# Residual row stores and gathers around the expert stage: store order on the sync queue and gather lookahead on GpSimd

A Trainium2 kernel in raw Bass, reviewed for correctness before it was run.

## The reference

~~~python
import numpy as np
import jax
import jax.numpy as jnp
def _softmax(x, axis=-1):
    return jax.nn.softmax(x, axis=axis)
def _gelu(x):
    return jax.nn.gelu(x, approximate=True)
def _silu(x):
    return jax.nn.silu(x)
def _sigmoid(x):
    return jax.nn.sigmoid(x)
def _layernorm(x, axis=-1, eps=1e-05):
    m = jnp.mean(x, axis=axis, keepdims=True)
    v = jnp.var(x, axis=axis, keepdims=True)
    return (x - m) / jnp.sqrt(v + eps)
def _scatter_add(tgt, idx, src, axis=0):
    return tgt.at[idx].add(src)
def _segment_sum(src, seg, n):
    return jax.ops.segment_sum(src, seg, n)
kernel_name = 'mk_gps_d1_gnn_r8_674c07'
def setup_inputs(seed: int=0):
    np.random.seed(seed)
    _w = jnp.asarray
    def _rec_inputs():
        import jax
        import jax.numpy as jnp
        _gk = jax.random.key(seed)
        x = -0.0002117 + 1 * jax.random.normal(jax.random.fold_in(_gk, 1), (1250, 512), jnp.float32)
        src = jax.random.randint(jax.random.fold_in(_gk, 2), (20000,), 0, 1250, jnp.int32)
        dst = jax.random.randint(jax.random.fold_in(_gk, 3), (20000,), 0, 1250, jnp.int32)
        _o = jnp.argsort(dst, stable=True)
        src = src[_o]
        dst = dst[_o]
        return (x, src, dst)
    x, src, dst = _rec_inputs()
    def _L0_gnn_setup():
        import jax, jax.numpy as jnp
        import numpy as np
        N = 6250
        DIM = 512
        E = 18750
        key = jax.random.key(seed)
        k_x, k_src, k_dst, k_w, k_b = jax.random.split(key, 5)
        x = jax.random.normal(k_x, (N, DIM), dtype=jnp.float32)
        src = jax.random.randint(k_src, (E,), 0, N)
        dst = jax.random.randint(k_dst, (E,), 0, N)
        edge_index = jnp.stack([src, dst], axis=0)
        bound = 1.0 / np.sqrt(DIM)
        W = jax.random.uniform(k_w, (DIM, DIM), minval=-bound, maxval=bound, dtype=jnp.float32)
        b = jax.random.uniform(k_b, (DIM,), minval=-bound, maxval=bound, dtype=jnp.float32)
        alpha = jnp.float32(0.5)
        return {'x': x, 'edge_index': edge_index, 'num_nodes': N, 'alpha': alpha, 'W': W, 'b': b}
    _L0_gnn_all = _L0_gnn_setup()
    _L0_gnn_in = {k: v for k, v in _L0_gnn_all.items() if k in ('alpha', 'W', 'b')}
    del _L0_gnn_all
    def _L0_mix_setup():
        import jax, jax.numpy as jnp
        import numpy as np
        import math
        B, N, DIM = (4, 512, 512)
        HEADS, DH, NBF = (8, 64, 256)
        MLP_H = DIM * 2
        def layernorm(x, g, b, eps=1e-05):
            mu = jnp.mean(x, axis=-1, keepdims=True)
            var = jnp.mean(jnp.square(x - mu), axis=-1, keepdims=True)
            return (x - mu) * jax.lax.rsqrt(var + eps) * g + b
        def softmax_kernel(x, pmat):
            xp = jnp.einsum('bhnd,df->bhnf', x, pmat)
            xp = xp - jnp.max(xp, axis=-1, keepdims=True)
            return jnp.exp(xp) / math.sqrt(pmat.shape[-1])
        key = jax.random.key(seed)
        ks = jax.random.split(key, 8)
        s = lambda d: 1.0 / math.sqrt(d)
        return {'x': jax.random.normal(ks[0], (B, N, DIM), jnp.float32), 'Wqkv': jax.random.normal(ks[1], (DIM, 3 * HEADS * DH), jnp.float32) * s(DIM), 'bqkv': jnp.zeros((3 * HEADS * DH,), jnp.float32), 'Pmat': jax.random.normal(ks[2], (DH, NBF), jnp.float32), 'Wproj': jax.random.normal(ks[3], (HEADS * DH, DIM), jnp.float32) * s(HEADS * DH), 'bproj': jnp.zeros((DIM,), jnp.float32), 'W1': jax.random.normal(ks[4], (DIM, MLP_H), jnp.float32) * s(DIM), 'b1': jnp.zeros((MLP_H,), jnp.float32), 'W2': jax.random.normal(ks[5], (MLP_H, DIM), jnp.float32) * s(MLP_H), 'b2': jnp.zeros((DIM,), jnp.float32), 'g1': jnp.ones((DIM,), jnp.float32), 'be1': jnp.zeros((DIM,), jnp.float32), 'g2': jnp.ones((DIM,), jnp.float32), 'be2': jnp.zeros((DIM,), jnp.float32)}
    _L0_mix_all = _L0_mix_setup()
    _L0_mix_in = {k: v for k, v in _L0_mix_all.items() if k in ('Wqkv', 'bqkv', 'Pmat', 'Wproj', 'bproj', 'W1', 'b1', 'W2', 'b2', 'g1', 'be1', 'g2', 'be2')}
    del _L0_mix_all
    def _L0_ffn_setup():
        import jax, jax.numpy as jnp
        import numpy as np
        BINS = jnp.array([-1.5, -1.0, -0.5, 0.0, 0.5, 1.0, 1.5], dtype=jnp.float32)
        N_BINS = BINS.shape[0] + 1
        INDEX = 0
        key = jax.random.key(seed)
        k1, k2 = jax.random.split(key)
        x = jax.random.normal(k1, (8, 512, 512), dtype=jnp.float32)
        W = jax.random.normal(k2, (N_BINS, 512, 512), dtype=jnp.float32) * 0.02
        return {'x': x, 'W': W}
    _L0_ffn_all = _L0_ffn_setup()
    _L0_ffn_in = {k: v for k, v in _L0_ffn_all.items() if k in ('W',)}
    del _L0_ffn_all
    return {'x': x, 'src': src, 'dst': dst, 'L0_gnn_alpha': _L0_gnn_in['alpha'], 'L0_gnn_W': _L0_gnn_in['W'], 'L0_gnn_b': _L0_gnn_in['b'], 'L0_mix_Wqkv': _L0_mix_in['Wqkv'], 'L0_mix_bqkv': _L0_mix_in['bqkv'], 'L0_mix_Pmat': _L0_mix_in['Pmat'], 'L0_mix_Wproj': _L0_mix_in['Wproj'], 'L0_mix_bproj': _L0_mix_in['bproj'], 'L0_mix_W1': _L0_mix_in['W1'], 'L0_mix_b1': _L0_mix_in['b1'], 'L0_mix_W2': _L0_mix_in['W2'], 'L0_mix_b2': _L0_mix_in['b2'], 'L0_mix_g1': _L0_mix_in['g1'], 'L0_mix_be1': _L0_mix_in['be1'], 'L0_mix_g2': _L0_mix_in['g2'], 'L0_mix_be2': _L0_mix_in['be2'], 'L0_ffn_W': _L0_ffn_in['W']}
def reference(x, src, dst, L0_gnn_alpha, L0_gnn_W, L0_gnn_b, L0_mix_Wqkv, L0_mix_bqkv, L0_mix_Pmat, L0_mix_Wproj, L0_mix_bproj, L0_mix_W1, L0_mix_b1, L0_mix_W2, L0_mix_b2, L0_mix_g1, L0_mix_be1, L0_mix_g2, L0_mix_be2, L0_ffn_W):
    import jax
    import jax.numpy as jnp
    def _L0_gnn_ref(x, edge_index, num_nodes, alpha, W, b):
        import jax, jax.numpy as jnp
        import numpy as np
        N = 6250
        DIM = 512
        E = 18750
        src = edge_index[0]
        dst = edge_index[1]
        agg = jax.ops.segment_sum(x[src], dst, num_segments=num_nodes)
        deg = jax.ops.segment_sum(jnp.ones_like(dst, dtype=x.dtype), dst, num_segments=num_nodes)
        deg = jnp.maximum(deg, 1.0)
        agg = agg / deg[:, None]
        return x + alpha * (agg @ W.T + b)
    def _L0_mix_ref(x, Wqkv, bqkv, Pmat, Wproj, bproj, W1, b1, W2, b2, g1, be1, g2, be2):
        import jax, jax.numpy as jnp
        import numpy as np
        import math
        B, N, DIM = (4, 512, 512)
        HEADS, DH, NBF = (8, 64, 256)
        MLP_H = DIM * 2
        def layernorm(x, g, b, eps=1e-05):
            mu = jnp.mean(x, axis=-1, keepdims=True)
            var = jnp.mean(jnp.square(x - mu), axis=-1, keepdims=True)
            return (x - mu) * jax.lax.rsqrt(var + eps) * g + b
        def softmax_kernel(x, pmat):
            xp = jnp.einsum('bhnd,df->bhnf', x, pmat)
            xp = xp - jnp.max(xp, axis=-1, keepdims=True)
            return jnp.exp(xp) / math.sqrt(pmat.shape[-1])
        b, n, d = x.shape
        h = layernorm(x, g1, be1)
        qkv = h @ Wqkv + bqkv
        q, k, v = jnp.split(qkv, 3, axis=-1)
        to_heads = lambda t: t.reshape(b, n, HEADS, DH).transpose(0, 2, 1, 3)
        q, k, v = (to_heads(q), to_heads(k), to_heads(v))
        q_prime = softmax_kernel(q, Pmat)
        k_prime = softmax_kernel(k, Pmat)
        kv = jnp.einsum('bhnf,bhne->bhfe', k_prime, v)
        k_sum = jnp.sum(k_prime, axis=2) + 1e-06
        z = 1.0 / jnp.einsum('bhnf,bhf->bhn', q_prime, k_sum)[..., None]
        attn = jnp.einsum('bhnf,bhfe->bhne', q_prime, kv) * z
        attn = attn.transpose(0, 2, 1, 3).reshape(b, n, HEADS * DH)
        x = x + attn @ Wproj + bproj
        h2 = layernorm(x, g2, be2)
        mlp = jax.nn.gelu(h2 @ W1 + b1, approximate=False) @ W2 + b2
        return x + mlp
    def _L0_ffn_ref(x, W):
        import jax, jax.numpy as jnp
        import numpy as np
        BINS = jnp.array([-1.5, -1.0, -0.5, 0.0, 0.5, 1.0, 1.5], dtype=jnp.float32)
        N_BINS = BINS.shape[0] + 1
        INDEX = 0
        y = x[..., INDEX]
        mem = jnp.sum(y[..., None] > BINS, axis=-1)
        B, T, D = x.shape
        xf = x.reshape(B * T, D)
        memf = mem.reshape(B * T)
        out = jnp.zeros((B * T, W.shape[-1]), dtype=x.dtype)
        for k in range(N_BINS):
            sel = (memf == k)[:, None].astype(x.dtype)
            out = out + sel * (xf @ W[k])
        return out.reshape(B, T, W.shape[-1])
    edge_index = jnp.stack([src, dst])
    xn = _layernorm(x, axis=-1)
    x = x + _L0_gnn_ref(xn, edge_index, 1250, L0_gnn_alpha, L0_gnn_W, L0_gnn_b) + _L0_mix_ref(xn[None], L0_mix_Wqkv, L0_mix_bqkv, L0_mix_Pmat, L0_mix_Wproj, L0_mix_bproj, L0_mix_W1, L0_mix_b1, L0_mix_W2, L0_mix_b2, L0_mix_g1, L0_mix_be1, L0_mix_g2, L0_mix_be2)[0]
    x = x + _L0_ffn_ref(_layernorm(x, axis=-1)[None], L0_ffn_W)[0]
    return x
_drawn_inputs = setup_inputs
def setup_inputs(seed=0):
    import zlib
    import numpy as np
    out = dict(_drawn_inputs(seed))
    spreads = {'L0_mix_bqkv': (0.0, 0.1),
     'L0_mix_bproj': (0.0, 0.1),
     'L0_mix_b1': (0.0, 0.1),
     'L0_mix_b2': (0.0, 0.1),
     'L0_mix_g1': (1.0, 0.2),
     'L0_mix_be1': (0.0, 0.1),
     'L0_mix_g2': (1.0, 0.2),
     'L0_mix_be2': (0.0, 0.1)}
    factors = {'L0_gnn_b': 3.013}
    for name, (base, spread) in spreads.items():
        noise = np.random.default_rng([zlib.crc32(name.encode()), seed]).standard_normal(out[name].shape)
        drawn = base * np.exp(spread * noise) if base else spread * noise
        out[name] = jnp.asarray(drawn.astype(out[name].dtype))
    for name, factor in factors.items():
        out[name] = (out[name] * factor).astype(out[name].dtype)
    return out
~~~

## The kernel before

This version passed the check below.

Parts that the change does not touch are left out, as marked.

~~~python
from contextlib import ExitStack, nullcontext
import concourse.bass as bass
from concourse import mybir
F32 = mybir.dt.float32
F16 = mybir.dt.float16
BF16 = mybir.dt.bfloat16
I32 = mybir.dt.int32
F32R = mybir.dt.float32r
ALU = mybir.AluOpType
ACT = mybir.ActivationFunctionType
AX = mybir.AxisListType.X
EPS = 1e-5
KSUM_EPS = 1e-6
BINS = [-1.5, -1.0, -0.5, 0.0, 0.5, 1.0, 1.5]
def up(n):
    return (n + 31) // 32 * 32
def row_broadcast(row, n):
    return bass.AP(tensor=row.tensor, offset=row.offset, ap=[[0, n]] + [list(d) for d in row.ap])
class PsumPlan:
    def __init__(self):
        self.order, self.uses, self.next = {}, [0] * 8, 0
    def add(self, key, banks=tuple(range(8))):
# ... lines 23 to 28 left out
def build(nc, x, src, dst, alpha, gW, gb, Wqkv, bqkv, Pm, Wp, bp, W1, b1, W2, b2, g1, be1, g2, be2, FW, out):
    N, D = x.shape
    E = src.shape[0]
    T = 125
    NT = N // T
    EH = 4
    ER = E // (EH * T)
    C = D // 128
    DH, NF = Pm.shape
    H = D // DH
    PAIRS = H // 2
    M = W1.shape[1]
    MC = M // 128
    NB = len(BINS) + 1
    ST = 128
    SLOT_TILES = (N + NB * (ST - 1)) // ST
    SURE_TILES = (N + ST - 1) // ST
    GROUPS = [(0, 4), (4, 4), (8, 2)]
    CH = [(t * T, n * T) for t, n in GROUPS]
    NW = N + 2
    assert N == NT * T and E == ER * EH * T and DH == 64 and NF == 256 and CH[-1][0] + CH[-1][1] == N
    FC = NF // 128
    MAX_ROWS = 4096 // (EH * T)
# ... lines 52 to 98 left out
    for n in range(4):
# ... lines 100 to 102 left out
        if n >= 1:
            for t in tiles(n - 1):
                plan.add(("down", t))
        if n < 3:
            for m in range(MC):
# ... lines 108 to 160 left out
    eqT = at("eqT", [128, 2 * FC, N], F32, o_hn)
    acc = at("acc", [T, NT, D], F32, o_acc)
    ering = at("ering", [T, 4, 2 * NF], F32, o_ring)
    ohs = at("ohs", [T, EH, NW], BF16, o_ring)
# ... lines 165 to 169 left out
    AT = at("AT", [T, NT, N], F32, o_hT)
# ... lines 171 to 177 left out
    W_END = o_w + 4 * C * M * 4
    GC = CH[0][1]
# ... lines 180 to 189 left out
    assert o_qk + (SLOT_TILES + 2) * D * 4 <= o_hn
    res = at("res", [ST, SLOT_TILES, D], F32, o_hn)
    assert SLOT_TILES * D <= 2 * NT * D and o_acc == o_hn + NT * D * 4
    def small(name, shape, dtype):
# ... lines 194 to 272 left out
    d_xn = nc.dram_tensor("xn_kept", (T, NT * D), F32, kind="Internal").ap()
    d_acc = nc.dram_tensor("acc_kept", (T, NT * D), F32, kind="Internal").ap()
    d_den = nc.dram_tensor("den_scratch", (PAIRS, 2 * N), F32, kind="Internal").ap()
    d_z = nc.dram_tensor("z_scratch", (PAIRS, 2 * N), F32, kind="Internal").ap()
    d_y = nc.dram_tensor("y_rows", (N + 1, D), F32, kind="Internal").ap()
    d_res = nc.dram_tensor("residual_rows", (N + 1, D), F32, kind="Internal").ap()
    with ExitStack() as ctx:
        P = [ctx.enter_context(nc.psum_tensor(f"bank{i}", [128, 512], F32)) for i in range(8)]
        def sem(name):
            return ctx.enter_context(nc.semaphore(name))
# ... lines 283 to 285 left out
        ld = {k: sem("ld_" + k) for k in ("edges", "x", "gw", "bias", "pm", "wqk", "wv", "wp", "w1", "w2", "fw",
                                          "xn_out", "acc_out", "xn", "acc", "den", "dent", "z", "zb")}
        rows_out = {k: sem(k + "_rows_out") for k in ("y", "res", "zero")}
        ld_ys = [sem(f"ld_ys{i}") for i in range(SLOT_TILES)]
        ld_res = [sem(f"ld_res{i}") for i in range(SLOT_TILES)]
        out_written = sem("out_written")
        consts = sem("consts")
# ... lines 293 to 324 left out
        w_high = sem("w_high")
        w_low = sem("w_low")
        h2_split = sem("h2_split")
        g_split = sem("g_split")
        boh_ready = sem("boh_ready")
        slots_ready = sem("slots_ready")
        inv_ready = sem("inv_ready")
        block = ctx.enter_context(nc.Block())
        def filled(eng, key):
            place_, bank, _ = plan.order[key]
            if key[0] in ffn_filled:
                eng.wait_ge(ffn_filled[key[0]], key[1] + 1)
            else:
                eng.wait_ge(psum_filled, place_ + 1)
            return P[bank]
        def slot_tiles(eng):
            eng.wait_ge(slots_ready, 1)
            return eng.value_load(exr[0:1, SLOT_TILES:SLOT_TILES + 1], min_val=SURE_TILES, max_val=SLOT_TILES)
        def if_used(eng, s, used):
            return eng.If(used > s) if s >= SURE_TILES else nullcontext()
        def read_out(ins, key):
            ins.then_inc(bank_read[plan.order[key][1]], 1)
        def evacuated(eng, key):
            _, bank, before = plan.order[key]
            eng.wait_ge(bank_read[bank], before + 1)
        @block.sync
        def _(sp):
            sp.dma_start(edi[:, 0, :], dst.rearrange("(a e) -> a e", a=ER)).then_inc(ld["edges"], 16)
            sp.dma_start(edi[:, 1, :], src.rearrange("(a e) -> a e", a=ER)).then_inc(ld["edges"], 16)
            sp.dma_start(acc[:, :, :], x.rearrange("(t p) d -> p t d", p=T)).then_inc(ld["x"], 16)
            sp.dma_start(alc[:, :], row_broadcast(alpha, T)).then_inc(ld["bias"], 16)
            for tile, row in ((gbb, gb), (bvb, bqkv[2 * D:3 * D]), (bpb, bp), (b2b, b2)):
                sp.dma_start(tile[:, :], row_broadcast(row, T)).then_inc(ld["bias"], 16)
            for tile, row in ((g1c, g1), (be1c, be1), (g2c, g2), (be2c, be2), (bqkc, bqkv[0:2 * D]), (b1c, b1)):
                sp.dma_start(tile[:, :], row.rearrange("(c p) -> p c", p=128),
                             allow_slow_non_contiguous=True).then_inc(ld["bias"], 16)
            sp.dma_start(gws[:, :, :], gW.rearrange("(c p) d -> p c d", p=128)).then_inc(ld["gw"], 16)
            for i in range(2):
                sp.dma_start(pms[DH * i:DH * i + DH, :], Pm).then_inc(ld["pm"], 16)
            sp.dma_start(wvs[:, :, :], Wqkv[:, 2 * D:3 * D].rearrange("(c p) n -> p c n", p=128)).then_inc(ld["wv"], 16)
            sp.wait_ge(zeros_ready, 1)
            for rows in (d_y, d_res):
                sp.dma_start(rows[N:N + 1, :], zb[0:1, 0:D]).then_inc(rows_out["zero"], 16)
            filled(sp, ("agg", 2, C - 1))
            sp.dma_start(wqk[:, :, :], Wqkv[:, 0:2 * D].rearrange("(c p) n -> p c n", p=128)).then_inc(ld["wqk"], 16)
            sp.wait_ge(x_whole, NT)
            sp.dma_start(d_xn, xn[:, :, :].rearrange("p t d -> p (t d)")).then_inc(ld["xn_out"], 16)
            evacuated(sp, ("gnn", NT - 1))
            sp.dma_start(d_acc, acc[:, :, :].rearrange("p t d -> p (t d)")).then_inc(ld["acc_out"], 16)
            for p in range(PAIRS):
                if p == PAIRS - 2:
                    filled(sp, ("qk", p + 1, 2, 1))
                    sp.dma_start(xn[:, :, :].rearrange("p t d -> p (t d)"), d_xn).then_inc(ld["xn"], 16)
                    sp.dma_start(acc[:, :, :].rearrange("p t d -> p (t d)"), d_acc).then_inc(ld["acc"], 16)
                if p == PAIRS - 1:
                    filled(sp, ("kv", p, 1))
                    sp.dma_start(wps[:, :, :], Wp.rearrange("(c p) n -> p c n", p=128)).then_inc(ld["wp"], 16)
                if p == PAIRS - 2:
                    sp.dma_start(w1s[:, :].rearrange("p (c n) -> p c n", n=M),
                                 W1.rearrange("(c p) n -> p c n", p=128)).then_inc(ld["w1"], 16)
                evacuated(sp, ("att", p, 1, 2))
                sp.dma_start(d_den[p:p + 1, :], den[0:1, :]).then_inc(ld["den"], 16)
                sp.wait_ge(ld["den"], 16 * (p + 1))
                sp.dma_start(zt[:, :], d_den[p, :].rearrange("(q j) -> q j", q=T)).then_inc(ld["dent"], 16)
                sp.wait_ge(z_ready, p + 1)
                sp.dma_start(d_z[p, :].rearrange("(q j) -> q j", q=T), zr[:, :]).then_inc(ld["z"], 16)
                sp.wait_ge(ld["z"], 16 * (p + 1))
                if p:
                    sp.wait_ge(attn_ready, p)
                for i in range(2):
                    sp.dma_start(zb[DH * i:DH * i + DH, :],
                                 row_broadcast(d_z[p, i * N:(i + 1) * N], DH)).then_inc(ld["zb"], 16)
            sp.dma_start(w2s[:, :].rearrange("p (c n) -> p c n", n=D),
                         W2.rearrange("(c p) n -> p c n", p=128)).then_inc(ld["w2"], 16)
            sp.wait_ge(acc_x2, NT)
            sp.wait_ge(normed, 3 * NT)
            fwv = FW.rearrange("k (c p) n -> p (k c) n", p=128)
            fws = fw[:, :].rearrange("p (k n) -> p k n", n=D)
            sp.dma_start(fws[:, 0:2 * C, :], fwv[:, 0:2 * C, :]).then_inc(ld["fw"], 16)
            filled(sp, ("up", 2, MC - 1))
            for k in range(2, 6):
                sp.dma_start(fws[:, k * C:(k + 1) * C, :], fwv[:, k * C:(k + 1) * C, :]).then_inc(ld["fw"], 16)
            for g, (t0_, tn) in enumerate(GROUPS):
                def rows(d):
                    return d[t0_ * T:(t0_ + tn) * T, :].rearrange("(t p) d -> p t d", p=T)
                sp.wait_ge(normed, 3 * NT + t0_ + tn)
                sp.dma_start(rows(d_y), hn[:, t0_:t0_ + tn, :]).then_inc(rows_out["y"], 16)
                sp.dma_start(rows(d_res), acc[:, t0_:t0_ + tn, :]).then_inc(rows_out["res"], 16)
            filled(sp, ("down", NT - 1))
            for k in range(6, NB):
                sp.dma_start(fws[:, k * C:(k + 1) * C, :], fwv[:, k * C:(k + 1) * C, :]).then_inc(ld["fw"], 16)
        @block.gpsimd
        def _(gp):
            chain = [0]
            def link(ins):
                chain[0] += 1
                ins.then_inc(pool, 1)
                gp.wait_ge(pool, chain[0])
            nc.gpsimd.memset(ident[:, :], 0.0)
            nc.gpsimd.memset(onesb[:, :], 1.0)
            nc.gpsimd.memset(lower[:, :, :], 1.0)
            link(nc.gpsimd.memset(trib[:, :], 0.0))
            nc.gpsimd.affine_select(out=ident[:, :], in_=ident[:, :], compare_op=ALU.not_equal, fill=1.0, base=0,
                                    pattern=[[-1, 128]], channel_multiplier=1)
            nc.gpsimd.affine_select(out=trib[:, :], in_=trib[:, :], compare_op=ALU.is_ge, fill=1.0, base=0,
                                    pattern=[[-1, 128]], channel_multiplier=1)
            nc.gpsimd.affine_select(out=lower[:, :, :], in_=lower[:, :, :], compare_op=ALU.is_gt, fill=0.0, base=0,
                                    pattern=[[1, NB], [-1, NB]], channel_multiplier=0)
            nc.gpsimd.memset(ones[:, :], 1.0)
            small_ok = {"allow_small_or_imprecise_dtypes": True}
            nc.gpsimd.iota(krow[:, :], pattern=[[1, NB]], base=0, channel_multiplier=0, **small_ok)
            nc.gpsimd.iota(many[:, :, :], pattern=[[ST, NT], [0, NB]], base=0, channel_multiplier=0, **small_ok)
            nc.gpsimd.iota(iota[:, :], pattern=[[1, NW]], base=0, channel_multiplier=0, **small_ok)
            nc.gpsimd.iota(jrow[:, :], pattern=[[1, SLOT_TILES]], base=0, channel_multiplier=0, **small_ok)
            nc.gpsimd.iota(arow_e[:, 0, :], pattern=[[1, ER]], base=1, channel_multiplier=0, **small_ok)
            nc.gpsimd.iota(arow_e[:, 1, :], pattern=[[-1, ER]], base=ER, channel_multiplier=0, **small_ok)
            nc.gpsimd.iota(tval[:, :], pattern=[[-1, NT]], base=NT, channel_multiplier=0, **small_ok)
            nc.gpsimd.iota(prow[:, :], pattern=[[1, 1]], base=0, channel_multiplier=1, **small_ok)
            nc.gpsimd.iota(starts[:, :], pattern=[[ST, SLOT_TILES - 1]], base=ST, channel_multiplier=0, **small_ok)
            nc.gpsimd.iota(t0[:, 0:1], pattern=[[1, 1]], base=0, channel_multiplier=T, **small_ok)
            nc.gpsimd.iota(t0[:, 1:2], pattern=[[1, 1]], base=T - 1, channel_multiplier=T, **small_ok)
            link(nc.gpsimd.memset(kse[:, :], 0.0))
            link(nc.gpsimd.memset(kse[DH:DH + 1, :], NF * KSUM_EPS / 16))
            nc.gpsimd.memset(half[:, :], -0.5).then_inc(consts, 1)
            def rstd_by_sums(n, links):
                gp.wait_ge(summed, n)
                if n > 1:
                    gp.wait_ge(normed, NT * (n - 1))
                nc.gpsimd.tensor_scalar(nmean[:, :], sums[:, :], -1.0 / D, None, ALU.mult).then_inc(mean_ready, 1)
                gp.wait_ge(squared, n)
                link(nc.gpsimd.tensor_scalar(tmp[:, :], sqs[:, :], 1.0 / D, EPS, ALU.mult, ALU.add))
                link(nc.gpsimd.tensor_tensor(rstd[:, :], tmp[:, :], half[:, :], ALU.pow))
                nc.gpsimd.tensor_tensor(nmr[:, :], nmean[:, :], rstd[:, :], ALU.mult).then_inc(rstd_ready, 3)
            def rstd_by_stats(n, g):
                t0_, tn = GROUPS[g]
                s_ = slice(t0_, t0_ + tn)
                gp.wait_ge(stats, 3 * (n - 3) + g + 1)
                gp.wait_ge(normed, NT * (n - 1))
                nc.gpsimd.tensor_scalar(nmean[:, s_], mv[:, s_, 0], -1.0, None, ALU.mult)
                link(nc.gpsimd.tensor_scalar(tmp[:, s_], mv[:, s_, 1], EPS, None, ALU.add))
                link(nc.gpsimd.tensor_tensor(rstd[:, s_], tmp[:, s_], half[:, s_], ALU.pow))
                nc.gpsimd.tensor_tensor(nmr[:, s_], nmean[:, s_], rstd[:, s_], ALU.mult).then_inc(rstd_ready, 1)
            rstd_by_sums(1, link)
            rstd_by_sums(2, link)
            gp.wait_ge(ld["bias"], 16 * 11)
            link(nc.gpsimd.tensor_scalar(gbb[:, :], gbb[:, :], alc[:, 0:1], None, ALU.mult))
            for t in range(NT):
                link(nc.gpsimd.tensor_tensor(acc[:, t, :], acc[:, t, :], xn[:, t, :], ALU.add))
                add_b = nc.gpsimd.tensor_tensor(acc[:, t, :], acc[:, t, :], gbb[:, :], ALU.add)
            add_b.then_inc(acc_pre, 1)
            gp.wait_ge(x_high, 1)
            nc.gpsimd.tensor_tensor(xl[:, :, :], xn[:, :, :], xh[:, :, :].bitcast(F32), ALU.subtract).then_inc(x_low, 1)
            def split(whole, high, low):
                link(nc.gpsimd.tensor_copy(high, whole))
                return nc.gpsimd.tensor_tensor(low, whole, high.bitcast(F32), ALU.subtract)
            gp.wait_ge(ld["pm"], 32)
            split(pms[:, :], pmh[:, :], pml[:, :]).then_inc(p_split, 1)
            gp.wait_ge(ld["wv"], 16)
            filled(gp, ("A", NT - 1, 2))
            split(wvs[:, :, :], wvh[:, :, :], wvl[:, :, :]).then_inc(wv_split, 1)
            filled(gp, ("agg", 2, C - 1))
            for t in range(NT):
                nc.gpsimd.tensor_tensor(xn[:, t, :], xl[:, t, :].bitcast(F32), xh[:, t, :].bitcast(F32),
                                        ALU.add).then_inc(x_whole, 1)
            gp.wait_ge(ld["wqk"], 16)
            gp.wait_ge(ld["acc_out"], 16)
            split(wqk[:, :, :], wqkh[:, :, :], wqkl[:, :, :]).then_inc(wqk_split, 1)
            gp.wait_ge(ld["xn"], 16)
            for t in range(NT):
                add_b = nc.gpsimd.tensor_tensor(xn[:, t, :], xn[:, t, :], bpb[:, :], ALU.add)
            add_b.then_inc(xnb_ready, 1)
            gp.wait_ge(w_high, 1)
            nc.gpsimd.tensor_tensor(w1l[:, :], w1s[:, :], w1h[:, :].bitcast(F32), ALU.subtract).then_inc(w_low, 1)
            gp.wait_ge(ld["acc"], 16)
            for g in range(3):
                rstd_by_stats(3, g)
            for t in range(NT):
                if t == 2:
                    gp.wait_ge(w_high, 2)
                    nc.gpsimd.tensor_tensor(w2l[:, :], w2s[:, :], w2h[:, :].bitcast(F32),
                                            ALU.subtract).then_inc(w_low, 1)
                evacuated(gp, ("proj", t))
                link(nc.gpsimd.tensor_tensor(acc[:, t, :], acc[:, t, :], xn[:, t, :], ALU.add))
                nc.gpsimd.tensor_tensor(acc[:, t, :], acc[:, t, :], b2b[:, :], ALU.add).then_inc(acc_x2, 1)
            for g in range(3):
                rstd_by_stats(4, g)
            evacuated(gp, "tokens")
            gp.wait_ge(rows_out["zero"], 32)
            gp.wait_ge(rows_out["y"], 16 * 3)
            gp.wait_ge(rows_out["res"], 16 * 3)
            used = slot_tiles(gp)
            def fetch(rows, to, s, signal):
                with if_used(gp, s, used):
                    gp.indirect_dma_start(out=to[:, s, :], out_offset=None, in_=rows,
                                          in_offset=bass.IndirectOffsetOnAxis(ap=token[:, s:s + 1], axis=0)
                                          ).then_inc(signal[s], 16)
            ahead = 4
            for s in range(ahead):
                fetch(d_y, ys, s, ld_ys)
            for s in range(SLOT_TILES):
                if s + ahead < SLOT_TILES:
                    fetch(d_y, ys, s + ahead, ld_ys)
                fetch(d_res, res, s, ld_res)
                with if_used(gp, s, used):
                    evacuated(gp, ("ffn", s))
                    gp.indirect_dma_start(out=out, out_offset=bass.IndirectOffsetOnAxis(ap=token[:, s:s + 1], axis=0),
                                          in_=res[:, s, :], in_offset=None, bounds_check=N - 1, oob_is_err=False
                                          ).then_inc(out_written, 16)
            for s in range(SURE_TILES - 1, SLOT_TILES):
                with if_used(gp, s, used):
                    gp.wait_ge(out_written, 16 * (s + 1))
        @block.scalar
        def _(sc):
            def normalise(rows, to, n, g):
                sc.wait_ge(rstd_ready, 3 * (n - 1) + g + 1)
                for t in tiles(g):
                    nc.scalar.activation(to[:, t, :], rows[:, t, :], ACT.Identity, scale=rstd[:, t:t + 1],
                                         bias=nmr[:, t:t + 1]).then_inc(normed, 1)
            def square_rows(rows, to, n):
                sc.wait_ge(mean_ready, n)
                for t in range(NT):
                    ins = nc.scalar.activation(to[:, t, :], rows[:, t, :], ACT.Square, bias=nmean[:, t:t + 1],
                                               accum_out=sqs[:, t:t + 1])
                ins.then_inc(squared, 1)
            def sum_rows(rows, to, n):
                if n > 1:
                    sc.wait_ge(normed, NT * (n - 1))
                for t in range(NT):
                    ins = nc.scalar.activation(to[:, t, :], rows[:, t, :], ACT.Identity, accum_out=sums[:, t:t + 1])
                ins.then_inc(summed, 1)
            def counts_by_src(t):
                for j, (s0, sn) in enumerate(GROUPS):
                    bank = filled(sc, ("AT", t, j))
                    read_out(nc.scalar.copy(AT[:, s0:s0 + sn, t * T:(t + 1) * T],
                                            bank[0:T, 0:sn * T].rearrange("p (s d) -> p s d", d=T)), ("AT", t, j))
            sc.wait_ge(ld["x"], 16)
            sum_rows(acc, xn, 1)
            square_rows(acc, xn, 1)
            for t in range(NT):
                if t >= 2:
                    filled(sc, ("AT", t - 2, 2))
                for j, (c0, cn) in enumerate(CH):
                    bank = filled(sc, ("A", t, j))
                    read_out(nc.scalar.activation(arow[:, t % 2, c0:c0 + cn], bank[0:T, 0:cn], ACT.Identity,
                                                  accum_out=deg3[:, t, j:j + 1]), ("A", t, j))
                if t >= 1:
                    counts_by_src(t - 1)
                if t == 0:
                    for g in range(3):
                        normalise(acc, xn, 1, g)
                if t == 1:
                    sum_rows(xn, hn, 2)
                if t == 2:
                    square_rows(xn, hn, 2)
                if t == 3:
                    sc.wait_ge(squared, 2)
                    nc.scalar.copy(xh[:, :, :], xn[:, :, :]).then_inc(x_high, 1)
            counts_by_src(NT - 1)
            for k in range(C):
                bank = filled(sc, ("gWT", k))
                read_out(nc.scalar.copy(gwT[:, k, :], bank[:, :]), ("gWT", k))
            evacuated(sc, ("AT", NT - 1, 2))
            for n, (c0, cn) in enumerate(CH):
                for s in range(NT):
                    if n:
                        sc.wait_ge(at_low, NT * (n - 1) + s + 1)
                    if n and s < NT - 1:
                        sc.wait_ge(at_used, (NT - 1) * (n - 1) + s + 1)
                    elif n:
                        filled(sc, ("agg", n - 1, C - 1))
                    nc.scalar.copy(ath[:, s, 0:cn], AT[:, s, c0:c0 + cn]).then_inc(at_high, 1)
            for g in range(3):
                sc.wait_ge(x_whole, tiles(g)[-1] + 1)
                normalise(xn, hn, 2, g)
            filled(sc, ("gnn", NT - 1))
            sc.wait_ge(ld["bias"], 16 * 11)
            sc.wait_ge(ld["xn_out"], 16)
            for j, (c0, cn) in enumerate(CH):
                for c in range(C):
                    bank = filled(sc, ("hT", c, j))
                    nc.scalar.activation(hTh[:, c, c0:c0 + cn], bank[:, 0:cn], ACT.Identity,
                                         scale=g1c[:, c:c + 1], bias=be1c[:, c:c + 1])
                    read_out(nc.scalar.activation(hTf[:, c, c0:c0 + cn], bank[:, 0:cn], ACT.Identity,
                                                  scale=g1c[:, c:c + 1], bias=be1c[:, c:c + 1]), ("hT", c, j))
            def round_qk(p):
                for n, w in qk_groups:
                    c0, cn = CH[n]
                    bank = filled(sc, ("qk", p, n, w))
# ... lines 613 to 658 left out
            for n, (c0, cn) in enumerate(CH):
                if n:
                    filled(sc, ("down", GROUPS[n][0] - 1))
                for m in range(MC):
                    bank = filled(sc, ("up", n, m))
# ... lines 664 to 667 left out
            for g in range(3):
                normalise(acc, hn, 4, g)
            used = slot_tiles(sc)
            for s in range(SLOT_TILES):
# ... lines 672 to 677 left out
        def _(ve):
            chain = [0]
            def link(ins):
                chain[0] += 1
                ins.then_inc(dve, 1)
                ve.wait_ge(dve, chain[0])
            def statistics(rows, g):
                for t in tiles(g):
                    ins = nc.vector.bn_stats(st[:, t, :], rows[:, t, :])
                link(ins)
                for t in tiles(g):
# ... lines 689 to 705 left out
            read_out(nc.vector.tensor_scalar(rrow[:, 1, :], bank[0:NT, ER:2 * ER], t0[:, 0:1], None, ALU.is_ge),
                     "edge_range")
            evacuated(ve, "edge_range")
            link(nc.vector.tensor_tensor(rrow[:, 2, :], rrow[:, 0, :], rrow[:, 1, :], ALU.mult))
            nc.vector.tensor_tensor(rrow[:, 3, :], rrow[:, 2, :], arow_e[:, 0, :], ALU.mult)
# ... lines 711 to 720 left out
            ve.wait_ge(bounds_ready, 1)
            evacuated(ve, "edge_cols")
            turn = ve.alloc_register("dve_turn")
            ve.reg_mov(turn, 0)
# ... lines 725 to 735 left out
            def gnn_rows(t):
                bank = filled(ve, ("gnn", t))
                read_out(nc.vector.scalar_tensor_tensor(out=acc[:, t, :], in0=bank[0:T, :], scalar=coef[:, t:t + 1],
                                                        in1=acc[:, t, :], op0=ALU.mult, op1=ALU.add), ("gnn", t))
            evacuated(ve, ("A", NT - 1, 2))
            link(nc.vector.reduce_sum(deg[:, :], deg3[:, :, :], AX))
            link(nc.vector.tensor_scalar(deg[:, :], deg[:, :], 1.0, None, ALU.max))
# ... lines 743 to 767 left out
            for j, (c0, cn) in enumerate(CH):
                for c in range(C):
                    evacuated(ve, ("hT", c, j))
                    nc.vector.tensor_tensor(hTl[:, c, c0:c0 + cn], hTf[:, c, c0:c0 + cn],
                                            hTh[:, c, c0:c0 + cn].bitcast(F32), ALU.subtract).then_inc(h_split, 1)
# ... lines 773 to 799 left out
            for p in range(PAIRS):
                for t in range(NT):
                    for w, name in enumerate(("kf", "qf")):
                        g = 2 * (p * NT + t) + w
                        bank = filled(ve, (name, p, t))
                        if g >= 4:
                            q = g - 4
                            evacuated(ve, (("kf", "qf")[q % 2], q // 2 // NT, q // 2 % NT))
                        nc.vector.tensor_reduce(out=nmax[:, g % 4, :],
                                                in_=bank[0:T, :].rearrange("p (i f) -> p i f", i=2), op=ALU.max,
# ... lines 810 to 832 left out
            for g in range(3):
                for t in tiles(g):
                    bank = filled(ve, ("proj", t))
                    read_out(nc.vector.tensor_tensor(xn[:, t, :], bank[0:T, :], xn[:, t, :], ALU.add), ("proj", t))
                evacuated(ve, ("proj", tiles(g)[-1]))
                statistics(xn, g)
            def second_rest(g):
                _, cn = CH[g]
                for c in range(C):
                    evacuated(ve, ("h2T", c, g))
                    nc.vector.tensor_tensor(h2l[:, c, 0:cn], h2f[:, c, 0:cn], h2h[:, c, 0:cn].bitcast(F32),
                                            ALU.subtract).then_inc(h2_split, 1)
# ... lines 845 to 847 left out
            for n, (c0, cn) in enumerate(CH):
                for m in range(MC):
                    evacuated(ve, ("up", n, m))
                    link(nc.vector.tensor_copy(gh[:, m, 0:cn], gf[:, m, 0:cn]))
                    nc.vector.tensor_tensor(gl[:, m, 0:cn], gf[:, m, 0:cn], gh[:, m, 0:cn].bitcast(F32),
# ... lines 853 to 855 left out
                for t in tiles(n):
                    ve.wait_ge(acc_x2, t + 1)
                    bank = filled(ve, ("down", t))
                    read_out(nc.vector.tensor_tensor(acc[:, t, :], bank[0:T, :], acc[:, t, :], ALU.add),
                             ("down", t))
                evacuated(ve, ("down", tiles(n)[-1]))
                statistics(acc, n)
            ve.wait_ge(normed, 4 * NT)
            for j, edge in enumerate(BINS):
# ... lines 865 to 879 left out
            read_out(nc.vector.tensor_tensor(pr[:, :, :], bank[0:T, 0:NT * NB].rearrange("p (t k) -> p t k", k=NB),
                                             ctl[:, 1, 0:NB].unsqueeze(1).to_broadcast([T, NT, NB]), ALU.add), "rank")
            evacuated(ve, "rank")
            link(nc.vector.tensor_tensor(pr[:, :, :], pr[:, :, :], boh[:, :, :], ALU.mult))
            link(nc.vector.reduce_sum(posf[:, :], pr[:, :, :], AX))
# ... lines 885 to 909 left out
            for s in range(SLOT_TILES):
                with if_used(ve, s, used):
                    bank = filled(ve, ("ffn", s))
                    ve.wait_ge(ld_res[s], 16)
                    read_out(nc.vector.tensor_tensor(res[:, s, :], bank[:, :], res[:, s, :], ALU.add), ("ffn", s))
        @block.tensor
        def _(pe):
# ... lines 917 to 925 left out
            def split_product(out_, high_low, start=True, stop=True):
# ... lines 927 to 931 left out
                return ins
            def transposes(key, blocks, rows, cols, signal=psum_filled):
                bank = begin(key)
                for n, block_ in enumerate(blocks):
                    ins = nc.tensor.transpose(bank[0:cols, n * rows:(n + 1) * rows], block_, ident[0:rows, 0:rows])
                ins.then_inc(signal, 1)
            pe.wait_ge(consts, 1)
# ... lines 939 to 943 left out
            pe.wait_ge(bounds_ready, 1)
            first, last, turn, used, rows, large = (pe.alloc_register(f"pe_{k}") for k in
                                                    ("first", "last", "turn", "used", "rows", "large"))
            pe.reg_mov(large, 0)
            pe.reg_mov(turn, 0)
# ... lines 949 to 958 left out
            for t in range(NT):
                banks = [begin(("A", t, j)) for j in range(3)]
                pe.reg_load(first, bounds[t:t + 1, 0:1])
                pe.reg_load(last, bounds[t:t + 1, 1:2])
                pe.reg_sub(rows, last, first)
                many_rows = pe.snap(rows, min_val=0, max_val=ER)
                with pe.If(many_rows > MAX_ROWS - 1):
                    pe.reg_mov(large, 1)
# ... lines 967 to 974 left out
                if t >= 1:
                    for j, (s0, sn) in enumerate(GROUPS):
                        for jj in range(3):
                            evacuated(pe, ("A", t - 1, jj))
                        transposes(("AT", t - 1, j), [arow[:, (t - 1) % 2, s * T:(s + 1) * T]
                                                      for s in range(s0, s0 + sn)], T, T)
            for jj in range(3):
                evacuated(pe, ("A", NT - 1, jj))
            for j, (s0, sn) in enumerate(GROUPS):
                transposes(("AT", NT - 1, j), [arow[:, (NT - 1) % 2, s * T:(s + 1) * T]
# ... lines 985 to 988 left out
            for j in range(3):
                for t in (NT - 2, NT - 1):
                    evacuated(pe, ("AT", t, j))
            pe.wait_ge(x_low, 1)
            for n in range(4):
# ... lines 994 to 1016 left out
                for k in range(C):
                    evacuated(pe, ("gWT", k))
                    evacuated(pe, ("agg", n - 1, k))
                for t in tiles(n - 1):
                    bank = begin(("gnn", t))
# ... lines 1022 to 1047 left out
            for p in range(PAIRS):
                kvb = [begin(("kv", p, i)) for i in range(2)]
                def sum_and_transpose(t):
                    evacuated(pe, ("kf", p, t))
                    for i in range(2):
                        ins = nc.tensor.matmul(kvb[i][0:DH + 1, 0:NF], v65[:, t, 2 * p + i, :],
                                               ering[:, 2 * (t % 2), i * NF:(i + 1) * NF],
                                               start=(t == 0), stop=(t == NT - 1))
                        if t == NT - 1:
                            ins.then_inc(psum_filled, 1)
                    evacuated(pe, ("qf", p, t))
                    transposes(("qT", p, t), [ering[:, 2 * (t % 2) + 1, f * 128:(f + 1) * 128]
                                              for f in range(2 * FC)], T, 128)
                for t in range(NT):
                    for n, w in qk_groups:
                        if t == GROUPS[n][0]:
                            evacuated(pe, ("qk", p, n, w))
                    for w, name in ((1, "kf"), (0, "qf")):
                        bank = begin((name, p, t))
# ... lines 1067 to 1075 left out
                for i in range(2):
                    evacuated(pe, ("kv", p, i))
                transposes(("kvT", p), [kvT[:, i, f * 128:(f + 1) * 128] for i in range(2) for f in range(FC)],
                           DH + 1, 128)
                evacuated(pe, ("kvT", p))
                evacuated(pe, ("qT", p, NT - 1))
                for i in range(2):
                    for n, (c0, cn) in enumerate(CH):
# ... lines 1084 to 1101 left out
            for n in range(4):
# ... lines 1103 to 1107 left out
                if n >= 1:
                    pe.wait_ge(w_low, 2)
                    for t in tiles(n - 1):
                        r = slice((t - GROUPS[n - 1][0]) * T, (t - GROUPS[n - 1][0] + 1) * T)
                        bank = begin(("down", t))
                        for m in range(MC):
                            if t == GROUPS[n - 1][0]:
# ... lines 1115 to 1157 left out
            for s in range(SLOT_TILES):
                if s + 1 < SLOT_TILES:
                    transpose_slots(s + 1)
                with if_used(pe, s, used):
                    evacuated(pe, ("yT", s))
                    pe.reg_load(expert, exr[0:1, s:s + 1])
                    e = pe.snap(expert, min_val=0, max_val=NB - 1)
# ... lines 1165 to 1167 left out
_INS = ['x', 'src', 'dst', 'L0_gnn_alpha', 'L0_gnn_W', 'L0_gnn_b', 'L0_mix_Wqkv', 'L0_mix_bqkv', 'L0_mix_Pmat',
        'L0_mix_Wproj', 'L0_mix_bproj', 'L0_mix_W1', 'L0_mix_b1', 'L0_mix_W2', 'L0_mix_b2', 'L0_mix_g1', 'L0_mix_be1',
        'L0_mix_g2', 'L0_mix_be2', 'L0_ffn_W']
def kernel(**inputs):
# ... lines 1172 to 1176 left out
    for name in _INS:
# ... lines 1178 to 1181 left out
        args.append(nc.dram_tensor("in_" + name, a.shape, mybir.dt.from_np(a.dtype), kind="ExternalInput").ap())
    out = nc.dram_tensor("out", arrays["in_x"].shape, F32, kind="ExternalOutput").ap()
# ... lines 1184 to 1187 left out
~~~

## The change

The residual rows in `acc` are final once the second MLP product has been added, before the last layer norm has run. The sync queue therefore stores each group to `d_res` once that add is done, without waiting for that group's norm, and stores the normalised rows to `d_y` afterwards. On GpSimd the first gathers of `d_y` no longer wait for the residual stores. Residual gathers now run two slot tiles ahead of the tile being finished, with the `d_y` lookahead trimmed from four to three, so that the final add waits less for its residual.

~~~diff
--- before.py
+++ after.py
@@ -406,11 +406,12 @@
                 sp.dma_start(fws[:, k * C:(k + 1) * C, :], fwv[:, k * C:(k + 1) * C, :]).then_inc(ld["fw"], 16)
             for g, (t0_, tn) in enumerate(GROUPS):
                 def rows(d):
                     return d[t0_ * T:(t0_ + tn) * T, :].rearrange("(t p) d -> p t d", p=T)
+                evacuated(sp, ("down", t0_ + tn - 1))
+                sp.dma_start(rows(d_res), acc[:, t0_:t0_ + tn, :]).then_inc(rows_out["res"], 16)
                 sp.wait_ge(normed, 3 * NT + t0_ + tn)
                 sp.dma_start(rows(d_y), hn[:, t0_:t0_ + tn, :]).then_inc(rows_out["y"], 16)
-                sp.dma_start(rows(d_res), acc[:, t0_:t0_ + tn, :]).then_inc(rows_out["res"], 16)
             filled(sp, ("down", NT - 1))
             for k in range(6, NB):
                 sp.dma_start(fws[:, k * C:(k + 1) * C, :], fwv[:, k * C:(k + 1) * C, :]).then_inc(ld["fw"], 16)
         @block.gpsimd
@@ -510,22 +511,25 @@
                 rstd_by_stats(4, g)
             evacuated(gp, "tokens")
             gp.wait_ge(rows_out["zero"], 32)
             gp.wait_ge(rows_out["y"], 16 * 3)
-            gp.wait_ge(rows_out["res"], 16 * 3)
             used = slot_tiles(gp)
             def fetch(rows, to, s, signal):
                 with if_used(gp, s, used):
                     gp.indirect_dma_start(out=to[:, s, :], out_offset=None, in_=rows,
                                           in_offset=bass.IndirectOffsetOnAxis(ap=token[:, s:s + 1], axis=0)
                                           ).then_inc(signal[s], 16)
-            ahead = 4
+            ahead = 3
             for s in range(ahead):
                 fetch(d_y, ys, s, ld_ys)
+            gp.wait_ge(rows_out["res"], 16 * 3)
+            for s in range(ahead - 1):
+                fetch(d_res, res, s, ld_res)
             for s in range(SLOT_TILES):
                 if s + ahead < SLOT_TILES:
                     fetch(d_y, ys, s + ahead, ld_ys)
-                fetch(d_res, res, s, ld_res)
+                if s + ahead - 1 < SLOT_TILES:
+                    fetch(d_res, res, s + ahead - 1, ld_res)
                 with if_used(gp, s, used):
                     evacuated(gp, ("ffn", s))
                     gp.indirect_dma_start(out=out, out_offset=bass.IndirectOffsetOnAxis(ap=token[:, s:s + 1], axis=0),
                                           in_=res[:, s, :], in_offset=None, bounds_check=N - 1, oob_is_err=False
~~~

## The check

The check is the build for the chip, then a run in the instruction-level simulator with its race detector on. The run must end, and the outputs must be finite and agree with the reference within bounds. The ways it can end:

A. it passes
B. a data race: two accesses to the same memory (SBUF, PSUM or DRAM) that nothing orders, a PSUM bank conflict among them
C. a semaphore race: a wait that different increments can meet, or an increment or clear that is not ordered with a wait and can change what the wait sees
D. deadlock or hang: instructions wait on each other for ever, whether the build finds the cycle, the simulator stops, or the run times out
E. NaN or inf turns up in an output or on the way
F. wrong values: finite, but they differ from the reference by more than the check allows
G. a read of memory that was never written or still holds another tile's data, or an access out of bounds
H. the build refuses the kernel: no space, an operand or instruction that the hardware rules do not allow, or a check of the builder such as low-precision accumulation
I. the chip stops the program with an error

## The review, before the run

Sizes: `SLOT_TILES` = (1250 + 8·127)//128 = 17 and `SURE_TILES` = 10. `res` starts at `o_hn`. Each slot is 2 KiB per partition, so slots 0–9 lie on `hn` and slots 10–16 on the first seven tiles of `acc`. An early write into `res` could therefore destroy live data.

**The early store of `acc`.** This place deserves the least trust. The SP queue used to wait on `normed`. It now waits on `evacuated(sp, ("down", t0_ + tn - 1))`, which is tile 3, 7 or 9.
- The writer is VectorE's `tensor_tensor(acc[:, t, :], bank[0:T, :], acc[:, t, :], ALU.add)`, in tile order, each with `read_out`. The wait names only the last tile of the group.
- The kernel already relies on that pattern. VectorE waits on the same key before `statistics(acc, n)`, and SP waits on `("gnn", NT - 1)` before storing all of `acc` to `d_acc`.
- GpSimd's earlier adds into `acc` precede this through `ve.wait_ge(acc_x2, t + 1)`, and SP itself has waited for `acc_x2` at `NT`.
- Nothing shown writes `acc` between the down add and the `res` gathers. `statistics` and `normalise(acc, hn, 4, g)` only read it, so their overlap with the store is harmless.

**Semaphore meaning.** `bank_read[bank]` is shared by several readers, but `evacuated` waits for an exact place in that bank's plan. The visible scheme reuses a bank only after its previous reader, so increments stay ordered. A late SP wait is a `>=` on a count that only grows. All three keys exist, because the plan adds `("down", t)` for every tile.

**Sync queue progress.** For each group SP waits for down, then for `normed` at 34, 38 and 40. The down adds need W2, queued earlier, and no later SP transfer. ScalarE normalises only after all up products, and GpSimd's statistics do not wait for `rows_out`. There is no cycle. The last fw loads still follow the stores.

**Stores complete before gathers.** Each of `y` and `res` receives three increments of 16, and the waits ask for the full 48. `zero` receives 32 for the two padding rows. The `y` and `zero` waits precede every `d_y` gather. The moved `gp.wait_ge(rows_out["res"], 16 * 3)` precedes every `d_res` gather.

**First `d_y` gathers without the residual wait.** They write `ys`, which the assertion `o_qk + (SLOT_TILES + 2) * D * 4 <= o_hn` appears to keep below `hn` and `acc`. A residual store still in flight reads only `acc`. Earlier users of the `ys` space are still ordered by `evacuated(gp, "tokens")`. The declaration of `ys` is not shown, but it is indexed by `s` with one semaphore per slot, as a full array would be.

**Early `d_res` gathers.** These overwrite `hn` first.
- The `y` wait closes the store's reads of `hn`, and the `res` wait closes the store's reads of `acc`.
- The bin comparisons read `hn` before the token chain ends, and `tokens` is awaited.
- The normalisation's reads of `acc` end before `normed` reaches 40, which VectorE awaits before the bins.
- Slots never wrap, so running two ahead cannot overwrite a tile waiting for its scatter.

**Trip counts.** `d_y`: slots 0–2, then 3–16 from `s + 3`. `d_res`: slots 0–1, then 2–16 from `s + 2`. Each is issued once on its own `ld_ys[s]` or `ld_res[s]`. A conditional slot uses the same `used > s` test everywhere. The moved wait and the prologue (slots below 10) lie outside any conditional.

**Outstanding gathers.** Before the first ffn wait there are 4 + 3 = 7, against 5 + 1 = 6 before. A full descriptor ring is a small risk, but these transfers need no further compute to finish.

**Other checks.** VectorE adds only after `ld_res[s]`, and the scatter follows `evacuated(gp, ("ffn", s))`. The `out_written` drain is unchanged. Padding tokens read row N, zeroed earlier. Shapes, dtypes and arithmetic are the same.

Chances: A 90%, B 4%, C 1%, D 2%, E 0.5%, F 1%, G 0.5%, H 0.5%, I 0.5%.
Forecast: A.

## The result

The version failed with a semaphore race.

~~~text
SemaphoreRace: Pool (I-755) waits for semaphore $167 out_written >= 176, which can be met by Pool (I-651) (incremented it to 176) and also by Pool (I-695) (incremented it to 208): on hardware the wait may pass after either.
~~~

## The repair

A later version passed the same check. Against the failing version:

~~~diff
--- before.py
+++ after.py
@@ -528,21 +528,21 @@
                 if s + ahead < SLOT_TILES:
                     fetch(d_y, ys, s + ahead, ld_ys)
                 if s + ahead - 1 < SLOT_TILES:
                     fetch(d_res, res, s + ahead - 1, ld_res)
                 with if_used(gp, s, used):
                     evacuated(gp, ("ffn", s))
                     gp.indirect_dma_start(out=out, out_offset=bass.IndirectOffsetOnAxis(ap=token[:, s:s + 1], axis=0),
                                           in_=res[:, s, :], in_offset=None, bounds_check=N - 1, oob_is_err=False
                                           ).then_inc(out_written, 16)
-            for s in range(SURE_TILES - 1, SLOT_TILES):
-                with if_used(gp, s, used):
-                    gp.wait_ge(out_written, 16 * (s + 1))
+            written = gp.alloc_register("pool_written")
+            gp.reg_mul(written, used, 16)
+            gp.wait_ge(out_written, written)
         @block.scalar
         def _(sc):
             def normalise(rows, to, n, g):
                 sc.wait_ge(rstd_ready, 3 * (n - 1) + g + 1)
                 for t in tiles(g):
                     nc.scalar.activation(to[:, t, :], rows[:, t, :], ACT.Identity, scale=rstd[:, t:t + 1],
                                          bias=nmr[:, t:t + 1]).then_inc(normed, 1)
             def square_rows(rows, to, n):
                 sc.wait_ge(mean_ready, n)
~~~

## Why

The lines at fault are the drain, which the change left alone, together with the residual gather, which it moved. The drain is `for s in range(SURE_TILES - 1, SLOT_TILES):` with `gp.wait_ge(out_written, 16 * (s + 1))`. Every scatter to `out` adds 16 to the one semaphore `out_written`. The drain climbs through 160, 176, 192 and so on, up to 16 times the number of used slots. A step below that total that is still unmet when the wait is reached has a single meaning only if the open scatters finish in a known order.

Before the change they finished one after another. In trip s the old code issued `fetch(d_res, res, s, ld_res)` after scatter s-1 on the same GpSimd queue. VectorE's add for slot s runs `ve.wait_ge(ld_res[s], 16)`, and scatter s waits for that add through `evacuated(gp, ("ffn", s))`. So scatter s could not start until a gather queued behind scatter s-1 had completed. The Trainium skill, page "DMA: Bandwidth & Descriptors", says that a semaphore increment lands only after every earlier write from its SDMA engine, and that on the GpSimd path all 16 engines post one. A full count from the gather therefore implies that the earlier scatter is done. At the drain at most the last scatter was open, and only the last threshold was still unmet.

The change issues the gather for slot s+2 in trip s, ahead of scatter s. The gather for slot s now stands behind no scatter later than s-3. Scatters s-2, s-1 and s can be in flight together.

The tool's numbers fit this. 176 is 16·11, so the wait is the drain at s = 10 and needs eleven scatters (slots 0–10). 208 is 16·13, the thirteenth, slot 12 if the scatters landed in order.

Suppose 13 slots were used. Scatter 12 waits for `ld_res[12]`, whose gather is issued in trip 10 after scatter 9. The wait for 160 is then already met. Scatters 10, 11 and 12 are unordered, so any of them may bring the count to 176. That makes 176 the first ambiguous wait and 208 the last increment, which are the two values in the message.

The repair drops the loop and computes the total with `gp.reg_mul(written, used, 16)`. It then waits once with `gp.wait_ge(out_written, written)`. The total is reached only when every scatter has landed, in whatever order, so the wait has one meaning. This cures the ambiguity and does not merely hide it. It does not put the scatters back in sequence, and nothing shown needs that: each reads its own slot of `res`, each row of `out` is written by one scatter alone, and padding tokens, which hold N, are skipped by `bounds_check=N - 1`. All three new lines belong to the repair.

Several lines of the change play no part. These are the earlier `d_res` store on the sync queue, the moved `rows_out["res"]` wait and the `d_y` lookahead of 3. The gather for `ys[s]` stood behind scatter s-5 before and stands behind scatter s-4 now, so it never ordered the scatters more tightly than the residual gather did, even though TensorE calls `transpose_slots(s + 1)` before the product for slot s.

The evidence does not settle the detector's exact rule for completion on one queue, nor the value of `used`. Thirteen is inferred from the message. Whether the old drain with the gather put back beside its scatter would pass with the other edits kept is not run.

## On a chip

Probably only the checker objects: an early pass of the 176 wait is possible on a chip, but nothing except the `used > s` tests runs between the drain's steps, and its last wait asks for 16 times `used`, which needs every scatter. This rests on the code, and on the page "DMA: Bandwidth & Descriptors" of the Trainium skill, which warns that DMAs in flight sharing one semaphore can fill each other's counts; no chip run is shown.

## The review in hindsight

The review gave C one per cent and forecast a pass. The step that went wrong is "The `out_written` drain is unchanged." It took unchanged text for unchanged safety and did not ask what had kept the increments of `out_written` in sequence.

The review held the pieces. It wrote "VectorE adds only after `ld_res[s]`, and the scatter follows `evacuated(gp, ("ffn", s))`", and that chain is what had serialised the scatters while the gather stood behind scatter s-1. It also tested the lookahead for overwritten tiles, with "Slots never wrap", and under "Outstanding gathers" it counted gathers in flight. It never counted scatters in flight.

The shown code was enough. Writing the queue order of trips 10 to 12 puts the gather for slot 12 ahead of scatter 10. Three scatters can then be open on one semaphore, while the drain, if more than ten slots are used, still waits for values below the total.

## What to carry to other kernels

When a prefetch moves earlier, look for completions that the old position had put in order, and recheck every wait that counts on that order, unchanged lines included. For each semaphore shared by several DMAs, count how many can be in flight at the wait. A threshold below the total issued is ambiguous as soon as two open DMAs that nothing orders could supply the missing counts. Wait for the exact total of all DMAs issued on the semaphore, with no further one issued until the wait has passed, from a register if it is known only at run time, or give each DMA in flight its own semaphore.
